# A change to a kernel

A Trainium2 kernel in raw Bass. Each change is traced through the code before it is run; then its result is given, and at the end why.

## The inputs

From the reference program:

~~~python
kernel_name = 'mk_adj_ffn_d1_adj_r2_f0e5ef'
~~~

The reference program's inputs, by name, type and shape:

~~~text
x: float32 [2048, 128]
adj: int32 [2048, 2048]
L0_gnn_positions: float32 [2048, 3]
L0_gnn_curv_feats: float32 [2048, 6]
L0_gnn_W: float32 [128, 128]
L0_gnn_a_l: float32 [8, 16]
L0_gnn_a_r: float32 [8, 16]
L0_gnn_Wc: float32 [8, 6]
L0_gnn_gate: float32 []
L0_ffn_ln1_w: float32 [128]
L0_ffn_ln2_w: float32 [128]
L0_ffn_wq: float32 [128, 128]
L0_ffn_wk: float32 [64, 128]
L0_ffn_wv: float32 [64, 128]
L0_ffn_wo: float32 [128, 128]
L0_ffn_router_w: float32 [8, 128]
L0_ffn_w1: float32 [8, 341, 128]
L0_ffn_w2: float32 [8, 128, 341]
L0_ffn_w3: float32 [8, 341, 128]
~~~

## The kernel

This version passes the check below. Parts that the changes do not touch are left out, as marked.

~~~python
from contextlib import ExitStack
import numpy as np
import concourse.bass as bass
from concourse import mybir
F32 = mybir.dt.float32
F32R = mybir.dt.float32r
BF16 = mybir.dt.bfloat16
I32 = mybir.dt.int32
ALU = mybir.AluOpType
ACT = mybir.ActivationFunctionType
AX = mybir.AxisListType
P = 128
N = 2048
C = 128
NT = N // P
H, D, CF = 8, 16, 6
GI = P // H
GROUPS = N // GI
GPT = P // GI
FR = GI * CF
ER_ROW, CJ_ROW, PAD_ROW, MASK_ROW = FR, FR + H, FR + H + CF, P - GI
HALF = N // 2
LSLOTS = 4
HW = 32
AVG = 4
AVN = AVG * GI
TBANK = [0, 1, 2, 1]
# ... lines 28 to 31 left out
NH, NKV, HD = 4, 2, 32
NREP = NH // NKV
ROPE_BASE = 10000.0
VW = 64
TC = 512
CUT = 1e30
LEAD, RATE = 28, 5
NE, HID = 8, 341
HK = [(0, 128), (128, 128), (256, HID - 256)]
# ... lines 41 to 54 left out
    gated = np.zeros((P, 2), np.float32)
# ... lines 56 to 71 left out
class Names:
    def __init__(self, nc, ctx):
        self.nc, self.ctx = nc, ctx
    def sb(self, name, shape, dt=F32):
        return self.ctx.enter_context(self.nc.sbuf_tensor(name, shape, dt))
    def ps(self, name, shape, dt=F32):
        return self.ctx.enter_context(self.nc.psum_tensor(name, shape, dt))
    def sem(self, name):
        return self.ctx.enter_context(self.nc.semaphore(name))
def chain(engine, semaphore, start=0):
    count = [start]
    def link(instruction):
        instruction.then_inc(semaphore, 1)
        count[0] += 1
        engine.wait_ge(semaphore, count[0])
    return link
def bc(ap, n):
    return ap.rearrange("p (a o) -> p a o", o=1).to_broadcast([ap.shape[0], ap.shape[1], n])
def graph_setup(nc, d, x_sb, values, er08, cj, ci, el08, feat, wlog, ident):
    with ExitStack() as ctx:
# ... lines 92 to 104 left out
        gated = m.sb("gs_gated", [P, 2])
        gate = m.sb("gs_gate", [P, 1])
        eps = m.sb("gs_eps", [P, 1])
        ps = m.ps("gs_ps", [P, 8, 512])
        loaded_x, loaded = m.sem("gs_loaded_x"), m.sem("gs_loaded")
# ... lines 110 to 114 left out
        spread, link_s = m.sem("gs_spread"), m.sem("gs_link")
        zeroed = m.sem("gs_zeroed")
        block = ctx.enter_context(nc.Block())
        @block.sync
        def _(sp):
            sp.dma_start(x_sb[:, :, :], d["x"].rearrange("(t p) c -> p t c", p=P)).then_inc(loaded_x, 16)
            for dst, name in ((ident, "ident"), (wt, "WT"), (arl, "a_rl"), (hsel, "headsel"), (nsel, "nodesel"),
                              (val, "curvw"), (coef, "coef"), (gated, "gated"), (ci, "curv_i")):
                sp.dma_start(dst[:, :], d[name]).then_inc(loaded, 16)
            sp.dma_start(gate[:, :], d["gate"].to_broadcast([P, 1])).then_inc(loaded, 16)
            for i in range(GI):
                sp.dma_start(cj[CF * i:CF * i + CF, :], d["curvT"]).then_inc(loaded, 16)
            sp.wait_ge(zeroed, 1)
            for b in range(2):
                sp.dma_start(feat[CJ_ROW:PAD_ROW, b, :], d["curvT"]).then_inc(spread, 16)
            sp.wait_ge(er_done, 4)
            for b in range(2):
                sp.dma_start(feat[ER_ROW:CJ_ROW, b, :], er08[0:H, :]).then_inc(spread, 16)
            sp.wait_ge(spread, 64)
        @block.gpsimd
        def _(pool):
            pool.memset(feat[96:P, :, :], 0.0).then_inc(zeroed, 1)
# ... lines 137 to 176 left out
        def _(act):
            act.wait_ge(centred, 1)
            act.activation(sq[:, :, :], xc[:, :, :], ACT.Square).then_inc(squared, 1)
            act.wait_ge(var_ready, 1)
            act.wait_ge(fixed, 1)
            act.activation(stat[:, 3, :], stat[:, 2, :], ACT.Sqrt, bias=eps[:, 0:1], scale=1.0 / C).then_inc(std_ready, 1)
            for q in range(4):
                act.wait_ge(e_ps, q + 1)
                act.mul(er08[:, 512 * q:512 * q + 512], ps[:, 4 + q, :], 1 - SLOPE).then_inc(er_done, 1)
        @block.tensor
        def _(pe):
# ... lines 188 to 196 left out
            for q in range(4):
                for k in range(4):
                    t = 4 * q + k
                    mm = pe.matmul(ps[:, q, P * k:P * k + P], xt[:, P * t:P * t + P], wt[:, :], start=True, stop=True)
# ... lines 201 to 208 left out
def graph_attention(nc, d, x_sb, values, er08, cj, ci, el08, feat, wlog, ident):
    AHEAD = 2
    with ExitStack() as ctx:
# ... lines 212 to 243 left out
        block = ctx.enter_context(nc.Block())
# ... lines 245 to 251 left out
        def moved(g, q):
            dst = probs_t[:, g // AVG % 2, 4 * q:4 * q + 4, :, GI * (g % AVG):GI * (g % AVG) + GI]
            src = tps[:, TBANK[q], :].rearrange("p (k i h) -> p k h i", k=4, h=H)
            return dst, src
        @block.sync
        def _(sp):
# ... lines 258 to 275 left out
        def _(dve):
# ... lines 277 to 282 left out
            def features(t, g):
# ... lines 284 to 286 left out
                col = t * GPT + g
                dve.tensor_scalar(feat[0:FR, g % 2, :], cj[:, :], ci[0:FR, bass.ds(col, 1)], 0.0,
                                  ALU.subtract, ALU.max).then_inc(feat_ready, 1)
            def add_half(t, g, half):
# ... lines 291 to 297 left out
                part = logits[:, s, HALF * half:HALF * half + HALF]
# ... lines 299 to 313 left out
            def output(t):
                dve.wait_ge(out_turned, t + 1)
                dve.reciprocal(rden[:, :], out_view[:, :, D]).then_inc(rden_ready, 1)
                dve.wait_ge(rden_ready, t + 1)
                dve.tensor_tensor(gout[:, :].rearrange("p (h e) -> p h e", e=D), out_view[:, :, 0:D], bc(rden[:, :], D),
                                  ALU.mult).then_inc(scaled, 1)
                dve.wait_ge(scaled, t + 1)
                xt = x_sb[:, bass.ds(t, 1), :].rearrange("p o c -> p (o c)")
                dve.tensor_tensor(xt, xt, gout[:, :], ALU.add).then_inc(out_done, 1)
# ... lines 323 to 331 left out
            def body(t, ahead, earlier):
# ... lines 333 to 351 left out
        def _(act):
# ... lines 353 to 375 left out
            def body(t, ahead, earlier):
                for g in range(GPT):
                    if g == AVG and earlier:
                        move_av(t - 1, 1)
                    u, v = divmod(g + 1, GPT)
                    if u == 0 or ahead:
                        exponent(t + u, v)
                    move(t, g, 0)
                    u, v = divmod(g + AHEAD + 1, GPT)
                    if u == 0 or ahead:
                        relu_part(t + u, v)
                    move(t, g, 2)
                    if g == GPT - 1:
                        move_av(t, 0)
# ... lines 390 to 392 left out
        def _(pe):
            def product(t, g, half):
                if half == 0:
                    pe.wait_ge(feat_ready, t * GPT + g + 1)
                    pe.wait_ge(mask_in[g % 2], 16 * (t * (GPT // 2) + g // 2 + 1))
                if not (isinstance(t, int) and t == 0 and g == 0):
                    pe.wait_ge(max_half, 2 * (t * GPT + g - 1) + half + 1)
                for q in (2 * half, 2 * half + 1):
                    mm = pe.matmul(lps[:, q, :], wlog[:, :], feat[:, g % 2, 512 * q:512 * q + 512], start=True, stop=True)
                mm.then_inc(logit_half, 1)
            def turn(t, g, q):
# ... lines 404 to 416 left out
                for k in range(4):
                    j = 4 * q + k
                    mm = pe.transpose(tps[:, TBANK[q], P * k:P * k + P], logits[:, g % LSLOTS, P * j:P * j + P], ident[:, :])
                mm.then_inc(turned, 1)
            def value_product(t, b, k):
# ... lines 422 to 427 left out
                for j in range(4 * k, 4 * k + 4):
                    for h in range(H):
                        r = HW * (h % 4)
                        mm = pe.matmul(avp[r:r + HW, AVN * (h // 4):AVN * (h // 4) + AVN],
# ... lines 432 to 435 left out
            def turn_out(t):
                pe.wait_ge(act_moved, 2 * (GPT * t + GPT + AVG + 1) if not (isinstance(t, int) and t == NT - 1) else 2 * GROUPS)
                pe.wait_ge(av_moved, 2 * t + 2)
                for q in range(2):
                    mm = pe.transpose(tps[:, 2, P * q:P * q + P], av_sb[:, q, :], ident[:, :])
# ... lines 441 to 444 left out
            def body(t, ahead, earlier):
# ... lines 446 to 466 left out
def block_input(nc, d, x_sb, y, ident, qs, ks, vx):
    with ExitStack() as ctx:
# ... lines 469 to 486 left out
        ps = m.ps("bi_ps", [P, 8, 512])
        loaded, tables = m.sem("bi_loaded"), m.sem("bi_tables")
        link_s, fixed = m.sem("bi_link"), m.sem("bi_fixed")
# ... lines 490 to 495 left out
        block = ctx.enter_context(nc.Block())
        @block.sync
        def _(sp):
# ... lines 499 to 506 left out
            for g in range(NKV):
                rows = slice(HD * g, HD * g + HD)
# ... lines 509 to 511 left out
            for h in range(NH):
                rows = slice(HD * h, HD * h + HD)
# ... lines 514 to 517 left out
        def _(pool):
            pool.memset(ks[3 * HD:3 * HD + 1, :, :].bitcast(F32), 1.0).then_inc(fixed, 1)
            pool.wait_ge(fixed, 1)
            pool.memset(vx[:, :, :, :], 0.0).then_inc(fixed, 1)
            pool.wait_ge(fixed, 2)
            pool.memset(vx[:, :, :, HD:HD + 1], 1.0).then_inc(fixed, 1)
        @block.vector
        def _(dve):
            link = chain(dve, link_s)
# ... lines 527 to 530 left out
            dve.tensor_tensor(y[:, :, :], x_sb[:, :, :], bc(stat[:, 1, :], C), ALU.subtract).then_inc(centred, 1)
            dve.wait_ge(squared, 1)
            dve.tensor_reduce(stat[:, 2, :], sq[:, :, :], AX.X, ALU.add).then_inc(sum_ready, 1)
            dve.wait_ge(std_ready, 1)
            link(dve.reciprocal(stat[:, 4, :], stat[:, 3, :]))
            dve.tensor_tensor(y[:, :, :], y[:, :, :], bc(stat[:, 4, :], C), ALU.mult).then_inc(y_ready, 1)
            dve.wait_ge(squared, 2)
            dve.tensor_reduce(stat[:, 5, :], sq[:, :, :], AX.X, ALU.add).then_inc(sum_ready, 1)
            dve.wait_ge(std_ready, 2)
            link(dve.reciprocal(stat[:, 7, :], stat[:, 6, :]))
            dve.tensor_tensor(sq[:, :, :], y[:, :, :], bc(stat[:, 7, :], C), ALU.mult).then_inc(h_ready, 1)
            dve.wait_ge(loaded, 96)
            for q in range(4):
                dve.wait_ge(ht_ps, q + 1)
                dve.tensor_scalar(ht[:, 512 * q:512 * q + 512], ps[:, q, :], ln1[:, 0:1], None, ALU.mult).then_inc(ht_ready, 1)
            dve.wait_ge(tables, 32)
            for q in range(4):
                cols = slice(512 * q, 512 * q + 512)
                for n, (rows, dst) in enumerate(((NKV * HD, kf), (NH * HD, qf))):
# ... lines 550 to 552 left out
                    dve.tensor_tensor(rot[0:rows, n, 0, :], ps[0:rows, bank, :], cos[0:rows, cols], ALU.mult).then_inc(rotated, 1)
                    dve.tensor_tensor(rot[0:rows, n, 1, :], ps[0:rows, bank + 1, :], sin[0:rows, cols], ALU.mult).then_inc(qk_used, 1)
                    dve.wait_ge(rotated, u + 1)
                    dve.wait_ge(qk_used, u + 1)
                    dve.tensor_tensor(dst[:, cols], rot[0:rows, n, 0, :], rot[0:rows, n, 1, :], ALU.add).then_inc(q_done, 1)
                    dve.wait_ge(q_done, u + 1)
            for src, hi, lo in ((kf, k_hi, k_lo), (qf, q_hi, q_lo)):
                last = dve.tensor_copy(hi[:, :], src[:, :]).then_inc(split, 1)
                dve.wait_ge(split, 1 if src is kf else 3)
                dve.tensor_tensor(lo[:, :], src[:, :], hi[:, :].bitcast(F32), ALU.subtract).then_inc(split, 1)
        @block.scalar
        def _(act):
            act.wait_ge(centred, 1)
            act.activation(sq[:, :, :], y[:, :, :], ACT.Square).then_inc(squared, 1)
            act.wait_ge(sum_ready, 1)
            act.activation(stat[:, 3, :], stat[:, 2, :], ACT.Sqrt, bias=eps[:, 0:1], scale=1.0 / C).then_inc(std_ready, 1)
            act.wait_ge(y_ready, 1)
            act.activation(sq[:, :, :], y[:, :, :], ACT.Square).then_inc(squared, 1)
            act.wait_ge(sum_ready, 2)
            act.activation(stat[:, 6, :], stat[:, 5, :], ACT.Sqrt, bias=eps[:, 1:2], scale=1.0 / C).then_inc(std_ready, 1)
            act.wait_ge(fixed, 3)
            for q in range(2):
                act.wait_ge(v_ps, q + 1)
                act.copy(vx[:, 8 * q:8 * q + 8, :, 0:HD],
                         ps[:, 2 * q, :].rearrange("p (t g e) -> p t g e", t=8, g=NKV)).then_inc(v_done, 1)
        @block.tensor
        def _(pe):
            pe.wait_ge(h_ready, 1)
            for q in range(4):
                for k in range(4):
                    mm = pe.transpose(ps[:, q, P * k:P * k + P], sq[:, 4 * q + k, :], ident[:, :])
                mm.then_inc(ht_ps, 1)
            pe.wait_ge(loaded, 96)
            for q in range(4):
                pe.wait_ge(ht_ready, q + 1 if q == 0 else 4)
                for n, w in enumerate((wk, wq)):
# ... lines 589 to 592 left out
                    for r in range(2):
                        mm = pe.matmul(ps[0:w.shape[2], bank + r, :], w[:, r, :], ht[:, 512 * q:512 * q + 512],
                                       start=True, stop=True)
                    mm.then_inc(qk_ps, 1)
            pe.wait_ge(qk_used, 8)
            pe.wait_ge(rotated, 8)
            for q in range(2):
                for k in range(8):
                    t = 8 * q + k
                    mm = pe.matmul(ps[:, 2 * q, 64 * k:64 * k + 64], ht[:, P * t:P * t + P], wv[:, :], start=True, stop=True)
                mm.then_inc(v_ps, 1)
def causal_attention(nc, d, qs, ks, vx, ident, u_sb):
    K = 3 * HD
# ... lines 606 to 626 left out
    with ExitStack() as ctx:
# ... lines 628 to 633 left out
        cut = m.sb("ca_cut", [P, 2, P])
# ... lines 635 to 637 left out
        ops = m.ps("ca_ops", [P, 2, TC])
        loaded, fixed, link_s = m.sem("ca_loaded"), m.sem("ca_fixed"), m.sem("ca_link")
# ... lines 640 to 645 left out
        block = ctx.enter_context(nc.Block())
        @block.sync
        def _(sp):
            sp.dma_start(cut[:, 0, :], d["causal_ts"]).then_inc(loaded, 16)
            sp.dma_start(cut[:, 1, :], d["causal_st"]).then_inc(loaded, 16)
            for c, (g, tc) in enumerate(chunks):
                sp.wait_ge(neg_copied, c + 1)
                for h in range(2):
                    dst = qs[K:K + 1, 2 * g + h, TC * tc:TC * tc + TC]
                    sp.dma_start(dst.bitcast(F32), negt[tiles_c * h:tiles_c * h + tiles_c, c, :].bitcast(F32)).then_inc(neg_row[c], 16)
        @block.vector
        def _(dve):
            link = chain(dve, link_s)
            dve.wait_ge(loaded, 32)
            dve.tensor_copy(identb[:, :], ident[:, :]).then_inc(fixed, 1)
            link(dve.memset(cutb[:, :, :], 0.0))
            dve.tensor_copy(cutb[:, 0, TC - P:TC], cut[:, 0, :]).then_inc(fixed, 1)
            dve.tensor_copy(cutb[:, 1, 0:P], cut[:, 1, :]).then_inc(fixed, 1)
            link(dve.memset(mx[:, :, :, :, :], -3e38))
            def take(n):
# ... lines 666 to 676 left out
                if n == last_of[c]:
                    dve.wait_ge(s_used, n + 1)
                    dve.tensor_reduce(neg[:, c, :, :], mx[:, c, :, :, :], AX.X, ALU.max, negate=True).then_inc(neg_ready, 1)
            def move_out(c):
                dve.wait_ge(pv_done, end_of[c] + 1)
                dve.tensor_copy(u_sb[:, chunks[c][0], TC * chunks[c][1]:TC * chunks[c][1] + TC], ops[:, c % 2, :]).then_inc(o_moved, 1)
# ... lines 683 to 691 left out
        def _(act):
            for u, (c, sj) in enumerate(units):
                off = max(0, P * sj - TC * chunks[c][1])
                act.wait_ge(t_ready, u + 1)
                if u >= 3:
                    act.wait_ge(pv_done, u - 2)
                act.activation(probs[:, u % 3, :, off:TC], tps[:, u % 2, :, off:TC], ACT.Exp,
                               scale=float(np.float32(1) / np.sqrt(np.float32(HD)))).then_inc(t_exp, 1)
        @block.tensor
        def _(pe):
            def by_target(n):
# ... lines 703 to 706 left out
                if h is None:
                    pe.wait_ge(neg_ready, c + 1)
                    pe.transpose(sps[0:2 * tiles_c, n % 2, 0:P], neg[:, c, :, :].rearrange("p h t -> p (h t)"),
                                 ident[:, :]).then_inc(s_ready, 1)
# ... lines 711 to 717 left out
            def by_source(u):
                c, sj = units[u]
                g, tc = chunks[c]
                off = max(0, P * sj - TC * tc)
# ... lines 722 to 726 left out
                for h in range(2):
                    if diag:
                        pe.matmul(tps[:, u % 2, h, off:TC], identb[:, :], cutb[:, 1, 0:TC - off], start=True, stop=False)
                    mm = pe.matmul(tps[:, u % 2, h, off:TC], ks[0:K + 1, g, P * sj:P * sj + P],
                                   qs[0:K + 1, 2 * g + h, TC * tc + off:TC * tc + TC], start=not diag, stop=True)
                mm.then_inc(t_ready, 1)
            def values(u):
                c, sj = units[u]
                g, tc = chunks[c]
                off = max(0, P * sj - TC * tc)
# ... lines 737 to 739 left out
                for h in range(2):
                    mm = pe.matmul(ops[VW * h:VW * h + VW, c % 2, off:TC], vx[:, sj, g, :], probs[:, u % 3, h, off:TC],
                                   start=(sj == 0), stop=(u == end_of[c]), skip_group_check=True)
                mm.then_inc(pv_done, 1)
            pe.wait_ge(fixed, 3)
            for n in range(due(0)):
                by_target(n)
            for u in range(len(units)):
                by_source(u)
                for n in range(due(u), due(u + 1)):
                    by_target(n)
                if u:
                    values(u - 1)
            values(len(units) - 1)
def project(nc, d, y, u_sb):
    with ExitStack() as ctx:
        m = Names(nc, ctx)
        wo = m.sb("pj_wo", [P, 2, 256])
        parts = m.sb("pj_parts", [P, 2, NH, C])
        total = m.sb("pj_total", [P, 2, C])
        rden = m.sb("pj_rden", [P, 2, NH])
        ps = m.ps("pj_ps", [P, 2, NH, 256])
        loaded, made, inverted, scaled, summed, added = (m.sem(f"pj_{n}") for n in
                                                         ("loaded", "made", "inverted", "scaled", "summed", "added"))
        block = ctx.enter_context(nc.Block())
        @block.sync
        def _(sp):
            sp.dma_start(wo[:, :, :], d["woX"]).then_inc(loaded, 16)
        @block.vector
        def _(dve):
            for t in range(NT):
                b = t % 2
                dve.wait_ge(made, t + 1)
                dve.reciprocal(rden[:, b, :], ps[:, b, :, C]).then_inc(inverted, 1)
                dve.wait_ge(inverted, t + 1)
                if t >= 2:
                    dve.wait_ge(summed, t - 1)
                dve.tensor_tensor(parts[:, b, :, :], ps[:, b, :, 0:C], bc(rden[:, b, :], C), ALU.mult).then_inc(scaled, 1)
                dve.wait_ge(scaled, t + 1)
                if t >= 2:
                    dve.wait_ge(added, t - 1)
                dve.tensor_reduce(total[:, b, :], parts[:, b, :, :].rearrange("p h c -> p c h"), AX.X,
                                  ALU.add).then_inc(summed, 1)
                dve.wait_ge(summed, t + 1)
                dve.tensor_tensor(y[:, t, :], y[:, t, :], total[:, b, :], ALU.add).then_inc(added, 1)
        @block.tensor
        def _(pe):
            pe.wait_ge(loaded, 16)
            for t in range(NT):
                if t >= 2:
                    pe.wait_ge(scaled, t - 1)
                for h in range(NH):
                    r = VW * (h % 2)
                    mm = pe.matmul(ps[:, t % 2, 2 * (h % 2) + h // 2, 0:C + 2], u_sb[r:r + VW, h // 2, P * t:P * t + P],
# ... lines 794 to 806 stand in the diff
        pr = m.sb("ex_pr", [P, NT, NE])
# ... lines 808 to 861 stand in the diff
            link(dve.memset(eps[:, :], RMS_EPS))
            dve.wait_ge(squared, 1)
            dve.tensor_reduce(stat[:, 0, :], sq[:, :, :], AX.X, ALU.add).then_inc(sum_ready, 1)
            dve.wait_ge(std_ready, 1)
            link(dve.reciprocal(stat[:, 2, :], stat[:, 1, :]))
# ... lines 867 to 940 stand in the diff
            for q in range(4):
                if q >= 2:
                    pe.wait_ge(ft_ready, q - 1)
                for k in range(4):
                    mm = pe.transpose(xps[:, q % 2, P * k:P * k + P], sq[:, 4 * q + k, :], ident[:, :])
                mm.then_inc(ft_ps, 1)
            pe.wait_ge(ft_ready, 4)
            pe.wait_ge(loaded, 48)
# ... lines 949 to 985 stand in the diff
        x_sb = m.sb("x_sb", [P, NT, C])
        ident = m.sb("ident_sb", [P, P])
        with ExitStack() as gctx:
            g = Names(nc, gctx)
            values = g.sb("g_values", [P, NT, H, HW])
            er08 = g.sb("g_er08", [P, N])
            cj = g.sb("g_cj", [FR, N])
            ci = g.sb("g_ci", [FR, GROUPS])
            el08 = g.sb("g_el08", [P, GROUPS])
            feat = g.sb("g_feat", [P, 2, N])
            wlog = g.sb("g_wlog", [P, P])
            args = (nc, d, x_sb, values, er08, cj, ci, el08, feat, wlog, ident)
            graph_setup(*args)
            graph_attention(*args)
        if stop_after == "graph":
            done = m.sem("dbg")
            block = ctx.enter_context(nc.Block())
            @block.sync
            def _(sp):
                sp.dma_start(out.rearrange("(t p) c -> p t c", p=P), x_sb[:, :, :]).then_inc(done, 16)
                sp.wait_ge(done, 16)
            return
        y = m.sb("y_sb", [P, NT, C])
        with ExitStack() as actx:
            a = Names(nc, actx)
            u_sb = a.sb("u_sb", [P, NKV, N])
            with ExitStack() as qctx:
                q = Names(nc, qctx)
                qs = q.sb("q_stack", [3 * HD + 1, NH, N], F32R)
                ks = q.sb("k_stack", [3 * HD + 1, NKV, N], F32R)
                vx = q.sb("v_values", [P, NT, NKV, VW])
                block_input(nc, d, x_sb, y, ident, qs, ks, vx)
                causal_attention(nc, d, qs, ks, vx, ident, u_sb)
            project(nc, d, y, u_sb)
        experts(nc, d, out, x_sb, y, ident)
def lay_out(x, adj, L0_gnn_positions, L0_gnn_curv_feats, L0_gnn_W, L0_gnn_a_l, L0_gnn_a_r, L0_gnn_Wc, L0_gnn_gate,
            L0_ffn_ln1_w, L0_ffn_ln2_w, L0_ffn_wq, L0_ffn_wk, L0_ffn_wv, L0_ffn_wo, L0_ffn_router_w, L0_ffn_w1,
            L0_ffn_w2, L0_ffn_w3):
    a = np.asarray
    curv = a(L0_gnn_curv_feats)
    wc = a(L0_gnn_Wc)
    curvw = np.ones((P, P), np.float32)
    curvw[:FR] = np.tile(wc.T, (GI, GI))
    curvw[CJ_ROW:PAD_ROW] = np.tile(wc.T, (1, GI))
    arrays = {
        "x": a(x), "adj": a(adj),
        "WT": a(L0_gnn_W).T,
        "a_rl": np.stack([a(L0_gnn_a_r).reshape(-1), a(L0_gnn_a_l).reshape(-1)], 1),
        "curvw": curvw, "curvT": curv.T, "curv_i": curv.reshape(GROUPS, FR).T,
# ... lines 1035 to 1043 stand in the diff
    wo = np.zeros((P, 2, 256), np.float32)
    for h in range(NH):
        r = VW * (h % 2)
        wo[r:r + HD, h // 2, 0:C] = a(L0_ffn_wo)[:, HD * h:HD * h + HD].T
        wo[r + HD, h // 2, C] = 1.0
    arrays["woX"] = wo
    arrays.update(constants())
    return {k: np.ascontiguousarray(v) for k, v in arrays.items()}
def kernel(**inputs):
    import concourse.bacc as bacc
    from concourse.bass_utils import run_bass_kernel_spmd
    nc = bacc.Bacc("TRN2", target_bir_lowering=False, num_devices=1)
    arrays = lay_out(**inputs)
    aps = {name: nc.dram_tensor(f"in_{name}", a.shape, mybir.dt.from_np(a.dtype), kind="ExternalInput").ap()
           for name, a in arrays.items()}
    out = nc.dram_tensor("out", (N, C), F32, kind="ExternalOutput").ap()
    program(nc, aps, out)
    r = run_bass_kernel_spmd(nc, [{f"in_{name}": a for name, a in arrays.items()}], core_ids=[0])
    return r.results[0]["out"]
~~~

## The check

Each version is built for the chip and then run in the instruction-level simulator with its race detector on. The run must end, and the outputs must be finite and agree with the reference within bounds. A version can fail by a data race, a semaphore race, a deadlock, NaN or inf, wrong values, a read of memory that it has not written, or a refusal by the build. The simulator fills memory that was never written with NaN and refuses most reads of bytes that still belong to an earlier tile.

## Change 1, to the kernel above

~~~diff
--- before.py
+++ after.py
@@ -794,13 +794,18 @@
                                    wo[r:r + VW, h // 2, 0:C + 2], start=True, stop=True)
                 mm.then_inc(made, 1)
 def experts(nc, d, out, x_sb, y, ident):
-    UN = len(HK)
+    UN, NCH = len(HK), N // TC
+    W1, W3, W2 = 0, HID, 2 * HID
+    WCOLS = 2 * HID + UN * C
+    scratch = nc.dram_tensor("routing_rows", (NE, N), F32).ap()
     with ExitStack() as ctx:
         m = Names(nc, ctx)
         sq = m.sb("ex_sq", [P, NT, C])
         stat = m.sb("ex_stat", [P, 3, NT])
         eps = m.sb("ex_eps", [P, 1])
         ft = m.sb("ex_ft", [P, N])
+        f_hi = m.sb("ex_f_hi", [P, N], F32R)
+        f_lo = m.sb("ex_f_lo", [P, N], F32R)
         ln2 = m.sb("ex_ln2", [P, 1])
         rw = m.sb("ex_rw", [P, NE])
         desc = m.sb("ex_desc", [P, NE])
@@ -808,54 +813,81 @@
         r = m.sb("ex_r", [P, 6, NT, NE])
         rs = m.sb("ex_rs", [P, 8, NT])
         wgt = m.sb("ex_wgt", [P, NT, NE])
-        w1 = m.sb("ex_w1", [P, 2, HID])
-        w3 = m.sb("ex_w3", [P, 2, HID])
-        w2 = m.sb("ex_w2", [P, 2, UN, C])
+        wgt_t = m.sb("ex_wgt_t", [P, P])
+        raw = m.sb("ex_raw", [P, 2, WCOLS])
+        w_hi = m.sb("ex_w_hi", [P, 2, WCOLS], F32R)
+        w_lo = m.sb("ex_w_lo", [P, 2, WCOLS], F32R)
+        wrow = m.sb("ex_wrow", [P, 2, N])
         gate = m.sb("ex_gate", [P, 2, TC])
-        hid = m.sb("ex_hid", [P, 2, UN, TC])
+        hid = m.sb("ex_hid", [P, 2, TC])
+        h_hi = m.sb("ex_h_hi", [P, 2, UN, TC], F32R)
+        h_lo = m.sb("ex_h_lo", [P, 2, UN, TC], F32R)
+        part = m.sb("ex_part", [P, 2, TC])
+        acc = m.sb("ex_acc", [P, N])
         aps = m.ps("ex_aps", [P, 2, TC])
         bps = m.ps("ex_bps", [P, 2, TC])
-        ops = m.ps("ex_ops", [P, 2, 4, C])
+        ops = m.ps("ex_ops", [P, 2, TC])
         xps = m.ps("ex_xps", [P, 2, 512])
-        loaded, link_s = m.sem("ex_loaded"), m.sem("ex_link")
+        loaded, link_s, zeroed = m.sem("ex_loaded"), m.sem("ex_link"), m.sem("ex_zeroed")
         squared, sum_ready, std_ready, f_ready = m.sem("ex_squared"), m.sem("ex_sum"), m.sem("ex_std"), m.sem("ex_f")
-        ft_ps, ft_ready = m.sem("ex_ft_ps"), m.sem("ex_ft_s")
+        ft_ps, ft_ready, f_split = m.sem("ex_ft_ps"), m.sem("ex_ft_s"), m.sem("ex_f_split")
         r_ps, shifted, r_exp = m.sem("ex_r_ps"), m.sem("ex_shifted"), m.sem("ex_r_exp")
+        wgt_ready, wgt_ps, wgt_rows, wgt_dram = m.sem("ex_wgt_s"), m.sem("ex_wgt_ps"), m.sem("ex_wgt_rows"), m.sem("ex_wgt_dram")
         w_in = [m.sem(f"ex_w_in{b}") for b in range(2)]
+        row_in = [m.sem(f"ex_row_in{b}") for b in range(2)]
+        w_high, w_low = m.sem("ex_w_high"), m.sem("ex_w_low")
         ab_ready = m.sem("ex_ab_ready")
         gated = m.sem("ex_gated")
-        hid_ready = m.sem("ex_hid_ready")
+        multiplied = m.sem("ex_multiplied")
+        high, low = m.sem("ex_high"), m.sem("ex_low")
         o_ready = m.sem("ex_o_ready")
-        combined = m.sem("ex_combined")
-        x_ready, stored = m.sem("ex_x_ready"), m.sem("ex_stored")
+        weighted, combined = m.sem("ex_weighted"), m.sem("ex_combined")
+        acc_ps, x_ready, total, stored = m.sem("ex_acc_ps"), m.sem("ex_x_ready"), m.sem("ex_total"), m.sem("ex_stored")
         block = ctx.enter_context(nc.Block())
-        NC_ = N // TC
         def pairs(engine, body):
             for b in range(2):
-                body(b, b, False)
-            with engine.Fori(1, NE // 2) as i:
+                body(b, b)
+            with engine.Fori(1, NE // 2 - 1) as i:
                 for b in range(2):
-                    body(2 * i + b, b, True)
+                    body(2 * i + b, b)
+            for b in range(2):
+                body(NE - 2 + b, b)
+        def is_at(e, value):
+            return isinstance(e, int) and e == value
         @block.sync
         def _(sp):
             sp.dma_start(ln2[:, :], d["ln2"]).then_inc(loaded, 16)
             sp.dma_start(rw[:, :], d["routerT"]).then_inc(loaded, 16)
             sp.dma_start(desc[:, :], d["descend"]).then_inc(loaded, 16)
-            def weights(e, b, earlier):
-                if earlier:
-                    sp.wait_ge(o_ready, NC_ * (e - 1))
-                ex = e if isinstance(e, int) else sp.snap(e)
-                one = bass.ds(ex, 1)
-                for dst, name in ((w1, "w1T"), (w3, "w3T")):
-                    sp.dma_start(dst[:, b, :], d[name][one].rearrange("o c k -> (o c) k")).then_inc(w_in[b], 16)
-                for k, (k0, n) in enumerate(HK):
-                    sp.dma_start(w2[0:n, b, k, :], d["w2T"][one, k0:k0 + n].rearrange("o k c -> (o k) c")).then_inc(w_in[b], 16)
-            pairs(sp, weights)
+            def weights(e, b):
+                if not (isinstance(e, int) and e < 2):
+                    sp.wait_ge(w_low, e - 1)
+                one = bass.ds(e if isinstance(e, int) else sp.snap(e), 1)
+                sp.dma_start(raw[:, b, :], d["experts"][one].rearrange("o p k -> (o p) k")).then_inc(w_in[b], 16)
+            def row(e, b):
+                if not (isinstance(e, int) and e < 2):
+                    sp.wait_ge(weighted, NCH * (e - 1))
+                one = bass.ds(e if isinstance(e, int) else sp.snap(e), 1)
+                sp.dma_start(wrow[:, b, :], scratch[one].to_broadcast([P, N])).then_inc(row_in[b], 16)
+            for b in range(2):
+                weights(b, b)
+            sp.wait_ge(wgt_rows, 1)
+            sp.dma_start(scratch.rearrange("e (t p) -> t e p", p=P), wgt_t[:, :]).then_inc(wgt_dram, 16)
+            sp.wait_ge(wgt_dram, 16)
+            for b in range(2):
+                row(b, b)
+            with sp.Fori(1, NE // 2) as i:
+                for b in range(2):
+                    weights(2 * i + b, b)
+                    row(2 * i + b, b)
             out_t = out.rearrange("(t p) c -> p t c", p=P)
-            for q in range(NC_):
-                sp.wait_ge(combined, 4 * NC_ * (NE - 1) + 4 * (q + 1))
+            for q in range(NCH):
+                sp.wait_ge(total, q + 1)
                 sp.dma_start(out_t[:, 4 * q:4 * q + 4, :], x_sb[:, 4 * q:4 * q + 4, :]).then_inc(stored, 16)
-            sp.wait_ge(stored, 16 * NC_)
+            sp.wait_ge(stored, 16 * NCH)
+        @block.gpsimd
+        def _(pool):
+            pool.memset(acc[:, :], 0.0).then_inc(zeroed, 1)
         @block.vector
         def _(dve):
             link = chain(dve, link_s)
@@ -867,74 +899,142 @@
             dve.tensor_tensor(sq[:, :, :], y[:, :, :], bc(stat[:, 2, :], C), ALU.mult).then_inc(f_ready, 1)
             dve.wait_ge(loaded, 48)
             for q in range(4):
+                cols = slice(512 * q, 512 * q + 512)
                 dve.wait_ge(ft_ps, q + 1)
-                dve.tensor_scalar(ft[:, 512 * q:512 * q + 512], xps[:, q % 2, :], ln2[:, 0:1], None, ALU.mult).then_inc(ft_ready, 1)
-            dve.tensor_tensor(x_sb[:, :, :], x_sb[:, :, :], y[:, :, :], ALU.add).then_inc(x_ready, 1)
-            dve.wait_ge(r_ps, 1)
-            link(dve.tensor_copy(r[:, 0, :, :], xps[:, 0, 0:NT * NE].rearrange("p (t e) -> p t e", e=NE)))
-            link(dve.tensor_reduce(rs[:, 0, :], r[:, 0, :, :], AX.X, ALU.max))
-            dve.tensor_tensor(r[:, 1, :, :], r[:, 0, :, :], bc(rs[:, 0, :], NE), ALU.subtract).then_inc(shifted, 1)
-            dve.wait_ge(r_exp, 1)
-            link(dve.tensor_reduce(rs[:, 1, :], r[:, 2, :, :], AX.X, ALU.add))
-            link(dve.reciprocal(rs[:, 2, :], rs[:, 1, :]))
-            link(dve.tensor_tensor(pr[:, :, :], r[:, 2, :, :], bc(rs[:, 2, :], NE), ALU.mult))
-            marks = desc[:, :].rearrange("p (o e) -> p o e", o=1).to_broadcast([P, NT, NE])
-            def first_largest(src, largest, mark, hot):
-                link(dve.tensor_reduce(rs[:, largest, :], src, AX.X, ALU.max))
-                link(dve.tensor_tensor(r[:, 0, :, :], src, bc(rs[:, largest, :], NE), ALU.is_ge))
-                link(dve.tensor_tensor(r[:, 1, :, :], r[:, 0, :, :], marks, ALU.mult))
-                link(dve.tensor_reduce(rs[:, mark, :], r[:, 1, :, :], AX.X, ALU.max))
-                link(dve.tensor_tensor(r[:, hot, :, :], r[:, 1, :, :], bc(rs[:, mark, :], NE), ALU.is_equal))
-            first_largest(pr[:, :, :], 3, 4, 3)
-            link(dve.scalar_tensor_tensor(r[:, 5, :, :], r[:, 3, :, :], -2.0, pr[:, :, :], ALU.mult, ALU.add))
-            first_largest(r[:, 5, :, :], 5, 4, 4)
-            link(dve.scalar_tensor_tensor(rs[:, 6, :], rs[:, 3, :], 1e-9, rs[:, 5, :], ALU.add, ALU.add))
-            link(dve.reciprocal(rs[:, 7, :], rs[:, 6, :]))
-            link(dve.tensor_tensor(r[:, 0, :, :], r[:, 3, :, :], r[:, 4, :, :], ALU.add))
-            link(dve.tensor_tensor(r[:, 1, :, :], r[:, 0, :, :], pr[:, :, :], ALU.mult))
-            link(dve.tensor_tensor(wgt[:, :, :], r[:, 1, :, :], bc(rs[:, 7, :], NE), ALU.mult))
+                dve.tensor_scalar(ft[:, cols], xps[:, q % 2, :], ln2[:, 0:1], None, ALU.mult).then_inc(ft_ready, 1)
+                dve.wait_ge(ft_ready, q + 1)
+                dve.tensor_copy(f_hi[:, cols], ft[:, cols]).then_inc(f_split, 1)
+                dve.wait_ge(f_split, 2 * q + 1)
+                dve.tensor_tensor(f_lo[:, cols], ft[:, cols], f_hi[:, cols].bitcast(F32), ALU.subtract).then_inc(f_split, 1)
+            def split_low(e, b):
+                dve.wait_ge(w_high, e + 1)
+                dve.tensor_tensor(w_lo[:, b, :], raw[:, b, :], w_hi[:, b, :].bitcast(F32), ALU.subtract).then_inc(w_low, 1)
+            split_low(0, 0)
+            def routing():
+                dve.wait_ge(r_ps, 1)
+                link(dve.tensor_copy(r[:, 0, :, :], xps[:, 0, 0:NT * NE].rearrange("p (t e) -> p t e", e=NE)))
+                link(dve.tensor_reduce(rs[:, 0, :], r[:, 0, :, :], AX.X, ALU.max))
+                dve.tensor_tensor(r[:, 1, :, :], r[:, 0, :, :], bc(rs[:, 0, :], NE), ALU.subtract).then_inc(shifted, 1)
+                dve.wait_ge(r_exp, 1)
+                link(dve.tensor_reduce(rs[:, 1, :], r[:, 2, :, :], AX.X, ALU.add))
+                link(dve.reciprocal(rs[:, 2, :], rs[:, 1, :]))
+                link(dve.tensor_tensor(pr[:, :, :], r[:, 2, :, :], bc(rs[:, 2, :], NE), ALU.mult))
+                marks = desc[:, :].rearrange("p (o e) -> p o e", o=1).to_broadcast([P, NT, NE])
+                def first_largest(src, largest, mark, hot):
+                    link(dve.tensor_reduce(rs[:, largest, :], src, AX.X, ALU.max))
+                    link(dve.tensor_tensor(r[:, 0, :, :], src, bc(rs[:, largest, :], NE), ALU.is_ge))
+                    link(dve.tensor_tensor(r[:, 1, :, :], r[:, 0, :, :], marks, ALU.mult))
+                    link(dve.tensor_reduce(rs[:, mark, :], r[:, 1, :, :], AX.X, ALU.max))
+                    link(dve.tensor_tensor(r[:, hot, :, :], r[:, 1, :, :], bc(rs[:, mark, :], NE), ALU.is_equal))
+                first_largest(pr[:, :, :], 3, 4, 3)
+                link(dve.scalar_tensor_tensor(r[:, 5, :, :], r[:, 3, :, :], -2.0, pr[:, :, :], ALU.mult, ALU.add))
+                first_largest(r[:, 5, :, :], 5, 4, 4)
+                link(dve.scalar_tensor_tensor(rs[:, 6, :], rs[:, 3, :], 1e-9, rs[:, 5, :], ALU.add, ALU.add))
+                link(dve.reciprocal(rs[:, 7, :], rs[:, 6, :]))
+                link(dve.tensor_tensor(r[:, 0, :, :], r[:, 3, :, :], r[:, 4, :, :], ALU.add))
+                link(dve.tensor_tensor(r[:, 1, :, :], r[:, 0, :, :], pr[:, :, :], ALU.mult))
+                dve.tensor_tensor(wgt[:, :, :], r[:, 1, :, :], bc(rs[:, 7, :], NE), ALU.mult).then_inc(wgt_ready, 1)
+            def routing_rows():
+                dve.wait_ge(wgt_ps, 1)
+                dve.tensor_copy(wgt_t[:, :], xps[:, 1, 0:P]).then_inc(wgt_rows, 1)
+                dve.tensor_tensor(x_sb[:, :, :], x_sb[:, :, :], y[:, :, :], ALU.add).then_inc(x_ready, 1)
+            def combine(e, b, tc):
+                n = NCH * e + tc
+                cols = slice(TC * tc, TC * tc + TC)
+                if tc == 0:
+                    dve.wait_ge(row_in[b], 16 * (e // 2 + 1) if isinstance(e, int) else 8 * (e - b + 2))
+                dve.wait_ge(o_ready, n + 1)
+                if not (is_at(e, 0) and tc < 2):
+                    dve.wait_ge(combined, n - 1)
+                dve.tensor_tensor(part[:, tc % 2, :], ops[:, tc % 2, :], wrow[:, b, cols], ALU.mult).then_inc(weighted, 1)
+                dve.wait_ge(weighted, n + 1)
+                if not is_at(e, 0):
+                    dve.wait_ge(combined, n - NCH + 1)
+                dve.tensor_tensor(acc[:, cols], acc[:, cols], part[:, tc % 2, :], ALU.add).then_inc(combined, 1)
+            def multiply(e, tc, k):
+                u = (NCH * e + tc) * UN + k
+                rows, s = HK[k][1], (tc * UN + k) % 2
+                dve.wait_ge(gated, u + 1)
+                if not (is_at(e, 0) and tc == 0 and k < 2):
+                    dve.wait_ge(low, u - 1)
+                dve.tensor_tensor(hid[0:rows, s, :], gate[0:rows, s, :], bps[0:rows, s, :], ALU.mult).then_inc(multiplied, 1)
+            def split_hidden(e, tc, k):
+                u = (NCH * e + tc) * UN + k
+                rows, s = HK[k][1], (tc * UN + k) % 2
+                dve.wait_ge(high, u + 1)
+                dve.tensor_tensor(h_lo[0:rows, tc % 2, k, :], hid[0:rows, s, :], h_hi[0:rows, tc % 2, k, :].bitcast(F32),
+                                  ALU.subtract).then_inc(low, 1)
+            def body(e, b):
+                for tc in range(NCH):
+                    for k in range(UN):
+                        multiply(e, tc, k)
+                        if k:
+                            split_hidden(e, tc, k - 1)
+                        elif tc:
+                            split_hidden(e, tc - 1, UN - 1)
+                        elif not is_at(e, 0):
+                            split_hidden(e - 1, NCH - 1, UN - 1)
+                        if is_at(e, 0) and tc == 1 and k == 0:
+                            routing_rows()
+                    if is_at(e, 0) and tc == 0:
+                        routing()
+                        dve.wait_ge(zeroed, 1)
+                    if tc:
+                        combine(e, b, tc - 1)
+                    elif not is_at(e, 0):
+                        combine(e - 1, 1 - b, NCH - 1)
+                    if tc == 1 and not is_at(e, NE - 1):
+                        split_low(e + 1, 1 - b)
+            pairs(dve, body)
+            split_hidden(NE - 1, NCH - 1, UN - 1)
+            combine(NE - 1, 1, NCH - 1)
             dve.wait_ge(x_ready, 1)
-            def combine(e, tc, no_wait=False):
-                dve.wait_ge(o_ready, NC_ * e + tc + 1)
-                if not isinstance(e, int) or e:
-                    dve.wait_ge(combined, 4 * (NC_ * (e - 1) + tc + 1))
-                for k in range(4):
-                    t = 4 * tc + k
-                    dve.scalar_tensor_tensor(x_sb[:, t, :], ops[:, tc % 2, k, :], wgt[:, t, bass.ds(e, 1)], x_sb[:, t, :],
-                                             ALU.mult, ALU.add).then_inc(combined, 1)
-            def body(e, b, earlier):
-                for tc in range(NC_):
-                    for k, (_, n) in enumerate(HK):
-                        u = (NC_ * e + tc) * UN + k
-                        dve.wait_ge(ab_ready, u + 1)
-                        dve.wait_ge(gated, u + 1)
-                        if k == 0 and not (isinstance(e, int) and e == 0 and tc < 2):
-                            dve.wait_ge(o_ready, NC_ * e + tc - 1)
-                        dve.tensor_tensor(hid[0:n, tc % 2, k, :], gate[0:n, (tc * UN + k) % 2, :],
-                                          bps[0:n, (tc * UN + k) % 2, :], ALU.mult).then_inc(hid_ready, 1)
-                    if tc:
-                        combine(e, tc - 1)
-                    elif earlier or b:
-                        combine(e - 1, NC_ - 1)
-            pairs(dve, body)
-            combine(NE - 1, NC_ - 1)
+            for q in range(NCH):
+                dve.wait_ge(acc_ps, q + 1)
+                xq = x_sb[:, 4 * q:4 * q + 4, :].rearrange("p t c -> p (t c)")
+                dve.tensor_tensor(xq, xq, xps[:, q % 2, :], ALU.add).then_inc(total, 1)
         @block.scalar
         def _(act):
+            def split_high(e, b):
+                act.wait_ge(w_in[b], 16 * (e // 2 + 1) if isinstance(e, int) else 8 * (e - b + 2))
+                if not (isinstance(e, int) and e < 2):
+                    act.wait_ge(o_ready, NCH * (e - 1))
+                act.copy(w_hi[:, b, :], raw[:, b, :]).then_inc(w_high, 1)
             act.activation(sq[:, :, :], y[:, :, :], ACT.Square).then_inc(squared, 1)
+            split_high(0, 0)
             act.wait_ge(sum_ready, 1)
             act.activation(stat[:, 1, :], stat[:, 0, :], ACT.Sqrt, bias=eps[:, 0:1], scale=1.0 / C).then_inc(std_ready, 1)
-            act.wait_ge(shifted, 1)
-            act.activation(r[:, 2, :, :], r[:, 1, :, :], ACT.Exp).then_inc(r_exp, 1)
-            def body(e, b, earlier):
-                for tc in range(NC_):
-                    for k, (_, n) in enumerate(HK):
-                        u = (NC_ * e + tc) * UN + k
-                        act.wait_ge(ab_ready, u + 1)
-                        if not (isinstance(e, int) and e == 0 and tc * UN + k < 2):
-                            act.wait_ge(hid_ready, u - 1)
-                        act.activation(gate[0:n, (tc * UN + k) % 2, :], aps[0:n, (tc * UN + k) % 2, :],
-                                       ACT.Silu).then_inc(gated, 1)
+            def silu(e, tc, k):
+                u = (NCH * e + tc) * UN + k
+                rows, s = HK[k][1], (tc * UN + k) % 2
+                act.wait_ge(ab_ready, u + 1)
+                if not (is_at(e, 0) and tc == 0 and k < 2):
+                    act.wait_ge(multiplied, u - 1)
+                act.activation(gate[0:rows, s, :], aps[0:rows, s, :], ACT.Silu).then_inc(gated, 1)
+            def round_hidden(e, tc, k):
+                n = NCH * e + tc
+                rows, s = HK[k][1], (tc * UN + k) % 2
+                act.wait_ge(multiplied, n * UN + k + 1)
+                if k == 0 and not (is_at(e, 0) and tc < 2):
+                    act.wait_ge(o_ready, n - 1)
+                act.copy(h_hi[0:rows, tc % 2, k, :], hid[0:rows, s, :]).then_inc(high, 1)
+            def body(e, b):
+                for tc in range(NCH):
+                    for k in range(UN):
+                        silu(e, tc, k)
+                        if k:
+                            round_hidden(e, tc, k - 1)
+                        elif tc:
+                            round_hidden(e, tc - 1, UN - 1)
+                        elif not is_at(e, 0):
+                            round_hidden(e - 1, NCH - 1, UN - 1)
+                    if is_at(e, 0) and tc == 0:
+                        act.wait_ge(shifted, 1)
+                        act.activation(r[:, 2, :, :], r[:, 1, :, :], ACT.Exp).then_inc(r_exp, 1)
+                    if tc == 1 and not is_at(e, NE - 1):
+                        split_high(e + 1, 1 - b)
             pairs(act, body)
+            round_hidden(NE - 1, NCH - 1, UN - 1)
         @block.tensor
         def _(pe):
             pe.wait_ge(f_ready, 1)
@@ -949,37 +1049,51 @@
             for t in range(NT):
                 mm = pe.matmul(xps[:, 0, NE * t:NE * t + NE], ft[:, P * t:P * t + P], rw[:, :], start=True, stop=True)
             mm.then_inc(r_ps, 1)
+            def product(dst, terms):
+                for i, (col, width, b, rows, hi, lo) in enumerate(terms):
+                    for j, (w, x) in enumerate(((w_hi, hi), (w_hi, lo), (w_lo, hi))):
+                        mm = pe.matmul(dst, w[0:rows, b, col:col + width], x, start=(i == 0 and j == 0),
+                                       stop=(i == len(terms) - 1 and j == 2))
+                return mm
+            def hidden(e, b, tc, k):
+                u = (NCH * e + tc) * UN + k
+                (k0, rows), s = HK[k], (tc * UN + k) % 2
+                cols = slice(TC * tc, TC * tc + TC)
+                if not (is_at(e, 0) and tc == 0 and k < 2):
+                    pe.wait_ge(multiplied, u - 1)
+                product(aps[0:rows, s, :], [(W1 + k0, rows, b, P, f_hi[:, cols], f_lo[:, cols])])
+                product(bps[0:rows, s, :], [(W3 + k0, rows, b, P, f_hi[:, cols], f_lo[:, cols])]).then_inc(ab_ready, 1)
             def output(e, b, tc):
-                n = NC_ * e + tc
-                pe.wait_ge(hid_ready, UN * (n + 1))
-                if not (isinstance(e, int) and e == 0 and tc < 2):
-                    pe.wait_ge(combined, 4 * (n - 1))
-                for t in range(4):
-                    for k, (_, rows) in enumerate(HK):
-                        mm = pe.matmul(ops[:, tc % 2, t, :], hid[0:rows, tc % 2, k, P * t:P * t + P], w2[0:rows, b, k, :],
-                                       start=(k == 0), stop=(k == UN - 1))
-                mm.then_inc(o_ready, 1)
-            def body(e, b, earlier):
-                if isinstance(e, int):
-                    pe.wait_ge(w_in[b], 16 * (2 + UN))
-                else:
-                    pe.wait_ge(w_in[b], 8 * (2 + UN) * (e - b + 2))
-                for tc in range(NC_):
-                    for k, (k0, n) in enumerate(HK):
-                        s = (tc * UN + k) % 2
-                        u = (NC_ * e + tc) * UN + k
-                        if not (isinstance(e, int) and e == 0 and tc * UN + k < 2):
-                            pe.wait_ge(hid_ready, u - 1)
-                        for w, dst in ((w1, aps), (w3, bps)):
-                            mm = pe.matmul(dst[0:n, s, :], w[:, b, k0:k0 + n], ft[:, TC * tc:TC * tc + TC],
-                                           start=True, stop=True)
-                        mm.then_inc(ab_ready, 1)
+                n = NCH * e + tc
+                pe.wait_ge(low, UN * (n + 1))
+                if not (is_at(e, 0) and tc < 2):
+                    pe.wait_ge(weighted, n - 1)
+                product(ops[:, tc % 2, :], [(W2 + C * k, C, b, rows, h_hi[0:rows, tc % 2, k, :], h_lo[0:rows, tc % 2, k, :])
+                                            for k, (_, rows) in enumerate(HK)]).then_inc(o_ready, 1)
+            def body(e, b):
+                pe.wait_ge(w_low, e + 1)
+                for tc in range(NCH):
+                    if is_at(e, 0):
+                        pe.wait_ge(f_split, 2 * (tc + 1))
+                    for k in range(UN):
+                        hidden(e, b, tc, k)
+                        if is_at(e, 0) and tc == 1 and k == 0:
+                            pe.wait_ge(wgt_ready, 1)
+                            pe.transpose(xps[:, 1, 0:P], wgt[:, :, :].rearrange("p t e -> p (t e)"), ident[:, :]).then_inc(wgt_ps, 1)
                     if tc:
                         output(e, b, tc - 1)
-                    elif earlier or b:
-                        output(e - 1, 1 - b, NC_ - 1)
+                    elif not is_at(e, 0):
+                        output(e - 1, 1 - b, NCH - 1)
             pairs(pe, body)
-            output(NE - 1, 1, NC_ - 1)
+            output(NE - 1, 1, NCH - 1)
+            for q in range(NCH):
+                pe.wait_ge(combined, NCH * (NE - 1) + q + 1)
+                if q >= 2:
+                    pe.wait_ge(total, q - 1)
+                for k in range(4):
+                    j = 4 * q + k
+                    mm = pe.transpose(xps[:, q % 2, P * k:P * k + P], acc[:, P * j:P * j + P], ident[:, :])
+                mm.then_inc(acc_ps, 1)
 def program(nc, d, out, stop_after=None):
     with ExitStack() as ctx:
         m = Names(nc, ctx)
@@ -1035,9 +1149,11 @@
         "gate": a(L0_gnn_gate).reshape(1, 1),
         "ln1": a(L0_ffn_ln1_w).reshape(C, 1), "ln2": a(L0_ffn_ln2_w).reshape(C, 1),
         "wvT": a(L0_ffn_wv).T, "routerT": a(L0_ffn_router_w).T,
-        "w1T": a(L0_ffn_w1).transpose(0, 2, 1), "w3T": a(L0_ffn_w3).transpose(0, 2, 1),
-        "w2T": a(L0_ffn_w2).transpose(0, 2, 1),
     }
+    w2t = np.zeros((NE, len(HK) * P, C), np.float32)
+    w2t[:, :HID] = a(L0_ffn_w2).transpose(0, 2, 1)
+    w2t = w2t.reshape(NE, len(HK), P, C).transpose(0, 2, 1, 3).reshape(NE, P, len(HK) * C)
+    arrays["experts"] = np.concatenate([a(L0_ffn_w1).transpose(0, 2, 1), a(L0_ffn_w3).transpose(0, 2, 1), w2t], 2)
     for name, w in (("wqT", a(L0_ffn_wq)), ("wkT", a(L0_ffn_wk))):
         partner = w.reshape(-1, 2, HD // 2, C)[:, ::-1].reshape(w.shape)
         arrays[name] = np.stack([w.T, partner.T])
~~~

### Trace

1. Diff in order.
   - Names: `NCH = 4`, `UN = 3`, `W1, W3, W2 = 0, 341, 682`, `WCOLS = 1066`, DRAM `scratch` (8, 2048).
   - SBUF: `f_hi/f_lo`, `raw`, `w_hi/w_lo`, `wrow`, `wgt_t`, `h_hi/h_lo`, `part`, `acc` come in; `w1/w3/w2` go; `hid` shrinks to two slots.
   - PSUM: `ops` becomes [P, 2, 512].
   - Semaphores: `zeroed`, `f_split`, `wgt_*`, `row_in`, `w_high`, `w_low`, `multiplied`, `high`, `low`, `weighted`, `acc_ps`, `total` are new; `hid_ready` goes.
   - `pairs` peels experts 6 and 7.
   - Sync loads one packed expert and one routing row per expert. Pool zeroes `acc`.
   - Vector, scalar and tensor are rewritten for three-term F32R products and an output transposed into `acc`. `lay_out` packs `experts`.

2. Space. Five 8192-byte tiles are 40960, three of 8528 are 25584, `wrow` is 16384, `gate`, `hid` and `part` are 12288, `h_hi` and `h_lo` are 24576. With about 5.4 KB of small tiles and 16.9 KB outside, the total is near 142 KB, far below about 208 KiB. PSUM is 2+2+2+2 = 8 banks, one bank per slot.

3. Packing. w1 transposed is (8, 128, 341), w3 the same. `w2t` is (8, 384, 128), reordered to (8, 128, 384); the concatenation is 1066 wide. Column `W2 + C*k` on partition p is hidden row 128k+p, matching `hid` chunk k. Rows past 85 of chunk 2 are zero and are not multiplied, since `rows` is 85.

4. Do the weight slots hold? `raw[b]` for expert e waits `w_low >= e - 1`, so split_low(e-2) is complete, and that waited on `w_high` for the same expert. `split_high(e+1)` waits `o_ready >= 4e`: every output through expert e-1 is done. For e=1 that is 4, and output(0,3) is issued in PE body 1, tc 0, before the split at tc 1. `w_lo` is written only after `w_high`, so it inherits that order. PE body waits `w_low >= e+1`. `w_in`: expert 3 waits 8*(3-1+2)=32, expert 4 waits 48, expert 7 waits 64; each is the exact total, with one load in flight per semaphore.

5. Sync order as a possible cycle. After weights 0 and 1, sync waits `wgt_rows`. Vector body 0 needs only expert 0's weights up to `routing_rows`, so nothing comes back. In the loop: weights(2) needs w_low 1, row(2) needs weighted 4 (combine(0,3), in body 1 tc 0), weights(3) needs w_low 2, row(3) needs weighted 8 (body 2 tc 0), weights(4) needs w_low 3, set in body 1 and used in body 3. Scalar in body 2 needs weights(3), already behind weighted 4. For the last trip, weights(6) sits behind row(5), weighted 16, body 4 tc 0; split_high(6) is in body 5. No cycle closes.

6. Routing start. PE issues hidden 0, 1, 2, then hidden u=3 (multiplied >= 2), then waits `wgt_ready`. Vector does multiply 0,1,2 with splits 0,1, then `routing()`; scalar reaches `wait_ge(shifted, 1)` after silu 2 and round 1, so `r_exp` arrives. Vector then multiplies u=3, needing gated 4: scalar silu 3 follows the Exp, and ab_ready 4 precedes PE's wait. `split_hidden(0, 2)` needs high 3, issued right after silu 3. Then `wgt_ps` is met. No stall.

7. Bank 1 of `xps`: the transpose of `wgt` follows PE's `ft_ready` 4 wait, so vector's q=3 read is over. Bank 0 is read by routing and next written after combined 29. Both ordered.

8. Routing rows. `wgt` flattens to t*8+e, so `wgt_t` row t*8+e holds 128 tokens; the store walks t, e, p in the same order. The shapes differ, (16,8,128) against (128,128); the `neg_row` copies already pair a 1x512 destination with a 4x128 source, and counts agree. Could row(0) read DRAM too early? The Trainium skill's DMA page says two DMAs on one queue are not ordered; `sp.wait_ge(wgt_dram, 16)` is the full count of the only increment, so it closes.

9. `wrow[b]` reuse: row(e) waits weighted 4(e-1), the last product of expert e-2. `row_in[b]` at tc 0: e=2 needs 32, e=7 needs 64. The later chunks follow on vector.

10. Hidden pipeline, u=0,1,2, then u=14 (expert 1, tc 0, k 2), then u=95. PE waits multiplied >= u-1, so multiply(u-2) has read `bps` and, through `gated`, silu has read `aps`. Twelve units per expert keep slot parity across experts. `hid[s]` at u waits low >= u-1: split(u-2), after high(u-2), so both readers are past. Vector has issued exactly splits 0..u-2 there (at u=14, low 13 comes from split 12). At the end split 95 follows the loop and scalar rounds it too.

11. `h_hi` slot: round at k=0 waits o_ready >= n-1, freeing output(n-2); `h_lo` inherits through `high`. PE output waits low >= 3(n+1), giving all three chunks. n=31 needs 96, supplied by the trailing split.

12. `ops` slot waits weighted >= n-1; combine waits o_ready n+1. `part` waits combined >= n-1; the add waits weighted n+1 and combined n-3 for the same `acc` columns. Expert 0 relies on `zeroed`, waited on before the first combine. Vector's waits on its own counters also cover the skill's warning that a same-engine read after write is not safe.

13. Ending. PE transposes `acc` chunk q after combined 28+q+1; q=2 waits total 1. The last combine reaches 32. `xq` takes [tokens, C] blocks in 4q+k order. Sync waits `total` q+1. `x_sb` already holds x+y from `routing_rows`, once only.

14. Arithmetic. out[C, TC] = w2 slice transposed times hidden, scaled per column by `wrow`: the token axis is the column, correct. hi·hi + hi·lo + lo·hi drops only lo·lo. Start is raised on the first of nine matmuls in a bank and the groups never interleave there. Each F32R operand is written through an F32R view by copy or subtract, as `k_hi` appears to be; both matmul operands are F32R.

15. Can the build object to an F32R stationary slice 85 columns wide, or one starting at column 341? The moving side is always 512. The start is 4-byte aligned as the element rule asks. Whether F32R wants an even stationary width the Trainium skill does not say; this stays open.

16. Weighing: no slot, bank or count disagrees and no waiting cycle was found. The riskiest new access is the row broadcast from `scratch`, closed by `sp.wait_ge(wgt_dram, 16)`. The leftover risk is a build refusal over the odd F32R slices. The forecast is a pass.

Verdict before the run: it passes the check (chance of passing: 80 in 100).

### Result

The version passed the check.

## Why change 1 passed

A near version deadlocked:

~~~text
DeadlockException: Deadlock detected!
simulate(): machine quiescent with 40 timeline(s) still parked — deadlock:
  core 0 I-5106: parked on SemWait { wait: SyncWait { sync_type: semaphore, id: 203, ant_name: Some("ex_wgt_rows"), wait_mode: sem_ge_imm, wait_value: Some(1), wait_reg: None }, receive_overhead_ns: 0 }
  core 0 I-5256: parked on SemWait { wait: SyncWait { sync_type: semaphore, id: 202, ant_name: Some("ex_wgt_ps"), wait_mode: sem_ge_imm, wait_value: Some(1), wait_reg: None }, receive_overhead_ns: 7 }
[cut]
~~~

From that version to this one:

~~~diff
--- before.py
+++ after.py
@@ -935,4 +935,5 @@
                 link(dve.tensor_tensor(r[:, 1, :, :], r[:, 0, :, :], pr[:, :, :], ALU.mult))
                 dve.tensor_tensor(wgt[:, :, :], r[:, 1, :, :], bc(rs[:, 7, :], NE), ALU.mult).then_inc(wgt_ready, 1)
+            def routing_rows():
                 dve.wait_ge(wgt_ps, 1)
                 dve.tensor_copy(wgt_t[:, :], xps[:, 1, 0:P]).then_inc(wgt_rows, 1)
@@ -974,4 +975,6 @@
                         elif not is_at(e, 0):
                             split_hidden(e - 1, NCH - 1, UN - 1)
+                        if is_at(e, 0) and tc == 1 and k == 0:
+                            routing_rows()
                     if is_at(e, 0) and tc == 0:
                         routing()
@@ -1075,7 +1078,7 @@
                     for k in range(UN):
                         hidden(e, b, tc, k)
-                    if is_at(e, 0) and tc == 1:
-                        pe.wait_ge(wgt_ready, 1)
-                        pe.transpose(xps[:, 1, 0:P], wgt[:, :, :].rearrange("p t e -> p (t e)"), ident[:, :]).then_inc(wgt_ps, 1)
+                        if is_at(e, 0) and tc == 1 and k == 0:
+                            pe.wait_ge(wgt_ready, 1)
+                            pe.transpose(xps[:, 1, 0:P], wgt[:, :, :].rearrange("p t e -> p (t e)"), ident[:, :]).then_inc(wgt_ps, 1)
                     if tc:
                         output(e, b, tc - 1)
~~~

The fragile place is the routing hand-off in expert 0. Vector needs the transposed weights (`wgt_ps`), and the tensor engine needs vector's products (`multiplied`) to free its PSUM slots.

In the near version `dve.wait_ge(wgt_ps, 1)` stood inside `routing()`, before the copy to `wgt_t`, after only three multiplies. The transpose stood after the whole `k` loop at `tc == 1`. Before it, `hidden(0, b, 1, 2)` has u = 5 and waits `multiplied >= 4`, but the fourth multiply sat behind vector's wait. The message shows waits parked on `ex_wgt_ps` and, likely sync's, on `ex_wgt_rows`. The tensor engine's own wait is probably in the cut part.

Here the transpose follows `hidden` u = 3, which waits only `multiplied >= 2`, already supplied by `tc == 0`. `routing_rows()` runs after multiply u = 3, so `multiplied` is 4 before vector waits. By the code either move alone would open the cycle; neither alone was run. `split_hidden(0, 0, 2)`, which also precedes that wait, needs `high` 3, and scalar issues that round right after silu u = 3. The deciding rule comes from the code: each engine's waits block its later instructions, so a wait's producer must not need them.

The trace in hindsight. The forecast was right. Step 6 decided it: it walks u = 3 with `multiplied >= 2`, the transpose, `gated` 4 and `high` 3, and finds `wgt_ps` met. It did not note that u = 5 needs `multiplied` 4, the count that makes a transpose after the `k` loop fatal when vector waits before its fourth multiply. Step 14 guessed about left-out lines with "as `k_hi` appears to be", though the new tiles are printed as `F32R`. The result settles step 15's doubt for the builder and simulator: slices 85 wide and starts at column 341 are accepted. A chip run was not made.

To carry over. When a one-time exchange between two engines is inserted into a pipelined loop, list the slot waits each engine passes before its half, and check that their increments are issued before the other engine's blocking wait.
